# A change to a kernel

A Trainium2 kernel in raw Bass. Each change is traced through the code before it is run; then its result is given, and at the end why.

## The inputs

From the reference program:

~~~python
kernel_name = 'mk_decoder_preln_d2_seqx_r8_6fa470'
~~~

The reference program's inputs, by name, type and shape:

~~~text
x: float32 [16, 64, 128]
ctx_768: float32 [16, 64, 96]
mask_BxS2_bk0: bool [16, 64]
L0_attn_qkv_kernel: float32 [128, 384]
L0_attn_qkv_bias: float32 [1, 384]
L0_xattn_Wq: float32 [128, 128]
L0_xattn_bq: float32 [128]
L0_xattn_Wk: float32 [96, 128]
L0_xattn_bk: float32 [128]
L0_xattn_Wv: float32 [96, 128]
L0_xattn_bv: float32 [128]
L0_ffn_gate_w: float32 [8, 128]
L0_ffn_w1: float32 [8, 128, 128]
L0_ffn_b1: float32 [8, 128]
L0_ffn_w2: float32 [8, 128, 128]
L0_ffn_b2: float32 [8, 128]
L0_ffn_w3: float32 [8, 128, 128]
L0_ffn_b3: float32 [8, 128]
L0_ffn_sw1: float32 [128, 128]
L0_ffn_sb1: float32 [128]
L0_ffn_sw2: float32 [128, 128]
L0_ffn_sb2: float32 [128]
L0_ffn_sw3: float32 [128, 128]
L0_ffn_sb3: float32 [128]
L1_attn_A: float32 [32, 32]
L1_attn_B: float32 [32, 128]
L1_attn_C: float32 [128, 32]
L1_attn_gamma: float32 [128]
L1_attn_beta: float32 [128]
L1_xattn_W_q: float32 [128, 512]
L1_xattn_W_k: float32 [96, 512]
L1_xattn_W_v: float32 [96, 512]
L1_xattn_W_o: float32 [512, 128]
L1_xattn_b_o: float32 [128]
L1_ffn_Wg: float32 [128, 8]
L1_ffn_W1: float32 [8, 128, 256]
L1_ffn_W2: float32 [8, 256, 128]
~~~

## The kernel

This version passes the check below. Parts that the changes do not touch are left out, as marked.

~~~python
import concourse.bass as bass
from concourse import mybir
from contextlib import ExitStack
def decoder_kernel(nc: bass.Bass, w, out):
    fp32 = mybir.dt.float32
    bf16 = mybir.dt.bfloat16
    int32 = mybir.dt.int32
    uint8 = mybir.dt.uint8
    ALU = mybir.AluOpType
    ACT = mybir.ActivationFunctionType
    AX = mybir.AxisListType
    B, S, D = w["x"].shape
    DC = w["ctx_768"].shape[2]
    P = 128
    NT = B * S // P
    N = B * S
    HALF = N // 2
    EPS = 1e-5
# ... lines 19 to 26 stand in the diff
    XATTN1_SCALE = DH1 ** -0.5
    NHP = H1 // 2
    E0 = 8
# ... lines 30 to 32 left out
    NS = 32
# ... lines 34 to 40 left out
    HT = NT // 2
    HB = B // 2
    ctx = ExitStack()
    with ctx:
        def sb(name, shape, dt=fp32):
            return ctx.enter_context(nc.sbuf_tensor(name, shape, dt))
        def sem(name):
            return ctx.enter_context(nc.semaphore(name))
        def per_row(ap, n):
            return ap.unsqueeze(2).broadcast_to([ap.shape[0], ap.shape[1], n])
        def per_col(ap, n):
            return ap.unsqueeze(1).broadcast_to([ap.shape[0], n, ap.shape[1]])
        bank = [ctx.enter_context(nc.psum_tensor(f"bank{i}", [P, 512], fp32)) for i in range(8)]
        X = sb("X", [P, NT, D])
        XN = sb("XN", [P, NT, D])
        XT = sb("XT", [P, N])
# ... lines 57 to 63 left out
        ident = sb("ident", [P, P])
        perm = sb("perm", [P, P], bf16)
        causal = sb("causal", [P, NPAIR, S], bf16)
        onesb = sb("onesb", [P, P], bf16)
        trib = sb("trib", [P, P], bf16)
# ... lines 69 to 75 stand in the diff
        Wv0 = sb("Wv0", [DC, D])
        bv0 = sb("bv0", [P, D])
# ... lines 78 to 98 left out
        KH = Wb[:, 0:N].rearrange("p (c n t) -> p n c t", c=CH, t=GT)
        VH = Wb[:, N:2 * N].rearrange("p (c n t) -> p n c t", c=CH, t=GT)
        QA = Wb[:, 2 * N:4 * N].rearrange("p (n g a) -> p n g a", g=2, a=S)
        masku = sb("masku", [P, N], uint8)
        maskf = sb("maskf", [P, N])
        maskrow = sb("maskrow", [1, N], bf16)
# ... lines 105 to 130 stand in the diff
        E0s = QKVT[:, 1, :]
# ... lines 132 to 150 left out
        add = sb("add", [P, E1], int32)
# ... lines 152 to 157 left out
        qkv_d = [nc.dram_tensor(f"{name}_scratch", [P, N], fp32).ap() for name in ("q", "k", "v")]
        o_d = nc.dram_tensor("o_scratch", [2, P, HALF], fp32).ap()
        def pair_of(name):
            return [sem(f"{name}_a"), sem(f"{name}_b")]
        ld_x = pair_of("ld_x")
        ld_ctx = sem("ld_ctx")
        ld_vecs = sem("ld_vecs")
# ... lines 165 to 174 left out
        c_fill = sem("c_fill")
# ... lines 176 to 181 stand in the diff
        l_root = pair_of("l_root")
        xt_psum = pair_of("xt_psum")
        xt_ready = pair_of("xt_ready")
        prep_psum = sem("prep_psum")
        prep_act = sem("prep_act")
        v0_psum = sem("v0_psum")
        v0_ready = sem("v0_ready")
        mask_ready = sem("mask_ready")
        kv_psum = sem("kv_psum")
        kv_ready = sem("kv_ready")
        kv_dve = sem("kv_dve")
        pow_psum = sem("pow_psum")
        pow_ready = sem("pow_ready")
        p_psum = pair_of("p_psum")
        k_copied = sem("k_copied")
        q_copied = sem("q_copied")
        v_copied = sem("v_copied")
# ... lines 199 to 203 left out
        ld_vh = sem("ld_vh")
# ... lines 205 to 221 stand in the diff
        o_dve = pair_of("o_dve")
# ... lines 223 to 229 stand in the diff
        b_sub = pair_of("b_sub")
# ... lines 231 to 233 left out
        b_trc = pair_of("b_trc")
        b_pv = pair_of("b_pv")
        b_added = pair_of("b_added")
# ... lines 237 to 281 left out
        def half(h):
            return slice(h * HALF, (h + 1) * HALF)
        def tiles(h):
            return slice(h * HT, (h + 1) * HT)
# ... lines 286 to 290 left out
        POWER_OF = {1: (A2, ((A1T, A1), (A1, A1T))), 2: (A4, ((A2T, A2), (A1, A2T), (A2, A2T))),
                    3: (A8, ((A4T, A4), (A4, A4T))), 4: (A16, ((A8T, A8), (A4, A8T), (A8, A8T))),
# ... lines 293 to 299 stand in the diff
            return tile[:, HB:B, :].rearrange("p n (c t) -> p n c t", t=GT)
        SEARCH = BITS // STEP
        @block.sync
        def _(sp):
# ... lines 304 to 315 left out
            sp.dma_start(Wk0[:, :], w["L0_xattn_Wk"]).then_inc(ld_x0, 16)
            sp.dma_start(Wv0[:, :], w["L0_xattn_Wv"]).then_inc(ld_x0, 16)
            sp.dma_start(Wq0[:, :], w["L0_xattn_Wq"]).then_inc(ld_x0, 16)
# ... lines 319 to 331 stand in the diff
            store(2, v_copied, st_v)
# ... lines 333 to 346 left out
            for h in range(2):
                sp.wait_ge(o_act[h], 1)
                sp.wait_ge(o_dve[h], 1)
                sp.dma_start(o_d[h, :, :].rearrange("(c e) (b s) -> e b c s", e=HD, s=S)
                             .rearrange("e b c s -> (e b) c s"), OT2).then_inc(st_o[h], 16)
# ... lines 352 to 359 stand in the diff
                                     ).then_inc(ld_f1, 16)
            for k, (b, t0, n) in enumerate(LAST[:-1]):
                sp.wait_ge(m_done, k + 1)
# ... lines 363 to 365 left out
        def _(pool):
# ... lines 367 to 386 left out
            nc.gpsimd.memset(trib[:, :], 1.0).then_inc(c_fill, 1)
# ... lines 388 to 430 stand in the diff
                    pool.wait_ge(b_added[h], 1)
# ... lines 432 to 537 left out
            weigh_probs(6)
# ... lines 539 to 545 stand in the diff
            def fill(n):
# ... lines 547 to 557 left out
            def keys_values1(j):
                h, i = j // 8, (j % 8) // 2
                if j == 0:
                    pe.wait_ge(ld_x0, 80)
                    pe.wait_ge(mask_ready, 2)
                    pe.wait_ge(pow_ready, 1)
                    pe.wait_ge(q_copied, 1)
# ... lines 565 to 571 stand in the diff
                    pe.wait_ge(f_h, 2 * (E0 + 1))
                if j >= 12:
                    pe.wait_ge(kv_ready, j - 5)
# ... lines 575 to 580 left out
            pe.wait_ge(c_warm, 1)
# ... lines 582 to 588 stand in the diff
            pe.wait_ge(c_wp, 1)
            pe.wait_ge(prep_act, 1)
# ... lines 591 to 612 left out
            def values0(h):
                pe.wait_ge(q_copied, 2)
                pe.wait_ge(v_copied, 2)
                for t in range(HT):
                    last = mm(bank[6 + h][:, t * P:(t + 1) * P], CTXT[:, (HT * h + t) * P:(HT * h + t + 1) * P],
# ... lines 618 to 711 stand in the diff
                pe.wait_ge(b_trc[h], 1)
                pe.wait_ge(v0_ready, 2)
# ... lines 714 to 720 stand in the diff
                pe.wait_ge(xt_ready[h], 3)
# ... lines 722 to 919 left out
            keys_values1(2)
# ... lines 921 to 984 stand in the diff
            weigh_values(15)
# ... lines 986 to 1141 left out
        def _(act):
# ... lines 1143 to 1147 left out
            for q in range(BQ):
                act.dma_start(Apow[q * NS:(q + 1) * NS, 0, q * NS:(q + 1) * NS], w["L1_attn_A"]
                              ).then_inc(ld_ssm, 16)
# ... lines 1151 to 1160 stand in the diff
            def by_head(bank_i):
                return bank[bank_i][:, :].rearrange("p (n h t) -> p n h t", h=CH, t=GT)
# ... lines 1163 to 1175 stand in the diff
            def ssm_operands():
                act.wait_ge(prep_psum, 4)
                act.wait_ge(c_fill, 4)
                AF(BT[:, :], bank[2][:, 0:NS], ACT.Copy)
                for q in range(BQ):
                    rows = slice(q * NS, (q + 1) * NS)
# ... lines 1182 to 1186 left out
            def keys_values1(j):
                h, i = j // 8, (j % 8) // 2
                act.wait_ge(kv_psum, j + 1)
                dst = K1T[:, i, half(h)] if j % 2 == 0 else V1[:, HT * h + i, :]
                AF(dst, bank[kv_bank(j)][:, :], ACT.Copy).then_inc(kv_ready, 1)
            def widen_keys(a):
                act.wait_ge(c_heads, 1)
                act.wait_ge(ld_kh, 16)
                AF(early(KB[:, a, :, :]), KH[:, 0:HB, :, :], ACT.Copy, scale=pairs[:, a:a + 1]).then_inc(kb_early, 1)
# ... lines 1196 to 1214 stand in the diff
                AF(Apow[:, first:first + n, :], bank[7][:, 0:n * P].rearrange("p (a n) -> p a n", a=n), ACT.Copy
                   ).then_inc(pow_ready, 1)
            def exponentials(n):
                act.wait_ge(a_sub, n + 1)
                AF(Es[:, n % 3, :], Es[:, n % 3, :], ACT.Exp, scale=ATTN_SCALE).then_inc(a_exp, 1)
            def copy_probs(n):
# ... lines 1221 to 1227 stand in the diff
                    act.wait_ge(st_o[0], 16)
                for part in range(2 if h == 1 else 1):
                    act.wait_ge(o_psum[h], part + 1)
# ... lines 1231 to 1249 stand in the diff
            def gate_copy(h):
                act.wait_ge(g_combt[h], 1)
                AF(combT[:, half(h)], bank[7][0:E0 + 1, :], ACT.Copy).then_inc(g_combc[h], 1)
# ... lines 1253 to 1308 left out
# ... lines 1309 to 1365 stand in the diff
# ... lines 1366 to 1485 left out
        def _(dve):
            V = nc.vector
            steps = [0]
            def then(ins):
                steps[0] += 1
                ins.then_inc(v_step, 1)
                dve.wait_ge(v_step, steps[0])
# ... lines 1493 to 1505 left out
            def ln_apply(n, h):
                dve.wait_ge(l_root[h], n + 1 if n < 4 else n + 2)
                if n >= 1:
                    dve.wait_ge(xt_ready[h], n)
                for t in range(h * HT, (h + 1) * HT):
                    V.tensor_scalar(XN[:, t, :], X[:, t, :], mv[:, t, 0:1], rs[:, 0, t:t + 1], ALU.subtract, ALU.mult
                                    ).then_inc(xn_ready[h], 1)
# ... lines 1513 to 1530 left out
# ... lines 1531 to 1545 stand in the diff
                dve.wait_ge(mask_ready, 1)
                dve.wait_ge(prep_act, 3)
                V.tensor_tensor(CTXTM, CTXT[:, :], CTXTM, ALU.mult).then_inc(mask_ready, 1)
# ... lines 1549 to 1560 left out
            def widen_keys(a):
                dve.wait_ge(c_heads, 1)
                dve.wait_ge(ld_kh, 16)
                V.tensor_scalar(early(KB[:, a, :, :]), KH[:, 0:HB, :, :], pairs[:, a:a + 1], None, ALU.mult
                                ).then_inc(kb_early, 1)
            def widen_queries():
                dve.wait_ge(ld_qh, 16)
                V.tensor_scalar(early(QA[:, :, 0, :]), QH[:, 0:HB, :, :], evens[:, 0:1], None, ALU.mult).then_inc(qa_early, 1)
            def value_blocks(g):
                dve.wait_ge(v2_psum, g + 1)
# ... lines 1571 to 1601 stand in the diff
                for g2 in range(2):
                    last = V.tensor_copy(
                        OT2[:, :, S // 2:S].rearrange("p c (q g t) -> p q g c t", q=4, g=2)[:, :, g2, :, :],
                        bank[7][0:S, :].rearrange("p (q g c t) -> p q g c t", q=4, g=2, c=CH)[:, :, g2, :, :])
# ... lines 1606 to 1616 stand in the diff
            def cross0_prob(h):
# ... lines 1618 to 1620 left out
                then(V.reciprocal(sm[:, NT + h, 2, 0:4], sm[:, NT + h, 1, 0:4]))
# ... lines 1622 to 1628 stand in the diff
# ... lines 1629 to 1767 left out
            def add_last():
                e = E1 - 1
                for k, (b, t0, n) in enumerate(LAST):
                    dve.wait_ge(m_down, 2 * e + k + 1)
                    for t in range(t0, t0 + n):
                        last = V.scalar_tensor_tensor(X[:, t, :], bank[b][:, (t - t0) * P:(t - t0 + 1) * P],
                                                      rt[:, 9, t, e:e + 1], X[:, t, :], ALU.mult, ALU.add)
# ... lines 1775 to 1826 stand in the diff
# ... lines 1827 to 1944 left out
~~~

## The check

Each version is built for the chip and then run in the instruction-level simulator with its race detector on. The run must end, and the outputs must be finite and agree with the reference within bounds. A version can fail by a data race, a semaphore race, a deadlock, NaN or inf, wrong values, a read of memory that it has not written, or a refusal by the build. The simulator fills memory that was never written with NaN and refuses most reads of bytes that still belong to an earlier tile. The race detector takes semaphore waits and drains, with what follows from them, as order. Queue order serves between TensorE's matmuls and transposes, except in the row-tile case below; on another engine it does not order a compute instruction's write after an earlier compute instruction's read, whatever the distance. It also counts as data races, when nothing orders them, two engines on one PSUM bank and 32-partition quadrant, reads included; two matmuls from different row tiles of one tiling mode into one bank and quadrant; and two Pool instructions in which different Q7 cores both read or both write the same 16 partitions, the cores being counted from each operand's start partition. A wait on an engine's compute instruction covers its earlier compute instructions. Most reads of SBUF or PSUM bytes last written under another tensor's name are refused, padding included.

## Change 1, to the kernel above

~~~diff
--- before.py
+++ after.py
@@ -19,8 +19,10 @@
     CH, HD = 16, 8
     GT = S // CH
     NPAIR = S // (2 * GT)
-    VW = 2 * HD + 1
-    VN = 2 * VW
+    VW = HD + 1
+    NP4 = 4
+    NM = B // 2
+    NU = B
     ATTN_SCALE = 1.0 / (2.0 * D) ** 0.5
     XATTN0_SCALE = 1.0 / float(D) ** 0.5
     H1, DH1 = 8, 64
@@ -69,7 +71,7 @@
         em8 = sb("em8", [P, NT, E0])
         jconst = sb("jconst", [P, NC, E1], int32)
         vecs = sb("vecs", [31, P])
-        cols = sb("cols", [P, 31])
+        cols = sb("cols", [P, 34])
         Wp = sb("Wp", [P, 3, D])
         Wq0 = sb("Wq0", [P, D])
         Wk0 = sb("Wk0", [DC, D])
@@ -105,26 +107,27 @@
         CTXTM = maskf[0:DC, :]
         QKVT = sb("QKVT", [P, 3, N])
         big = sb("big", [P, 16 * N])
-        KB = big[:, 8 * N:].rearrange("p (a n k) -> p a n k", a=NPAIR, k=S)
+        KB = big[:, 8 * N:12 * N].rearrange("p (a n k) -> p a n k", a=NP4, k=S)
         K1T = big[:, 0:4 * N].rearrange("p (a n) -> p a n", n=N)
         V1 = big[:, 4 * N:8 * N].rearrange("p (t n) -> p t n", t=NT)
         ys = big[:, 8 * N:].rearrange("p (e t d) -> p e t d", e=E1, d=D)
+        VD = big[:, 13 * N:14 * N].rearrange("p (n c t) -> p n c t", c=CH, t=GT)
+        biases = big[0:3, 14 * N:14 * N + P]
         V2 = sb("V2", [P, CH, S])
         QH = V2[:, :, :].rearrange("p c s -> p (c s)").rearrange("p (c n t) -> p n c t", c=CH, t=GT)
-        VB = B * NPAIR * VW
+        VB = NM * CH * 2 * VW
         VP = VB
-        att = sb("att", [P, VP + 2 * N])
-        Vb = att[:, 0:VB].rearrange("p (b q r v) -> p b q r v", b=B, r=2, v=VW)
+        att = sb("att", [P, 4 * N])
+        Vb = att[:, 0:VB].rearrange("p (m h n v) -> p m h n v", m=NM, n=2, v=VW)
         Opos = att[:, VP:VP + N].rearrange("p (h a e b) -> p h a e b", h=2, a=NPAIR, e=HD)
-        VD = att[:, VP:VP + 2 * N].rearrange("p (n r a) -> p n r a", r=2, a=S)
-        OT2 = att[0:S, VP + N:VP + 2 * N].rearrange("p (c s) -> p c s", s=S)
+        OT2 = big[0:S, 12 * N:13 * N].rearrange("p (c s) -> p c s", s=S)
         OT = sb("OT", [P, N])
-        pairs = sb("pairs", [P, NPAIR])
+        pairs = sb("pairs", [P, NP4])
         evens = sb("evens", [P, 2])
-        mx0 = sb("mx0", [P, B, NPAIR])
+        mx0 = sb("mx0", [P, NU, NPAIR])
         Es = sb("Es", [P, 3, 512])
         PTs = sb("PTs", [P, 2, 512])
-        rO = sb("rO", [P, B, NPAIR])
+        rO = sb("rO", [P, NU, NPAIR])
         K0T = sb("K0T", [P, N])
         V0 = sb("V0", [P, NT, D])
         Q0T = QKVT[:, 0, :]
@@ -176,6 +179,9 @@
         c_heads = sem("c_heads")
         c_wp = sem("c_wp")
         c_misc = sem("c_misc")
+        c_bias = sem("c_bias")
+        vd_early = sem("vd_early")
+        vd_late = sem("vd_late")
         v_step = sem("v_step")
         xn_ready = pair_of("xn_ready")
         l_var = pair_of("l_var")
@@ -205,17 +211,17 @@
         kb_early = sem("kb_early")
         kb_late = sem("kb_late")
         qa_early = sem("qa_early")
-        vd_pool = sem("vd_pool")
-        vd_act = sem("vd_act")
         v2_psum = sem("v2_psum")
         vb_act = sem("vb_act")
         vb_dve = sem("vb_dve")
         a_scores = sem("a_scores")
+        a_max = sem("a_max")
         a_sub = sem("a_sub")
         a_exp = sem("a_exp")
         a_tr = sem("a_tr")
         a_trc = sem("a_trc")
         a_pv = sem("a_pv")
+        a_inv = sem("a_inv")
         a_norm = sem("a_norm")
         o_psum = pair_of("o_psum")
         o_act = pair_of("o_act")
@@ -223,7 +229,6 @@
         st_o = pair_of("st_o")
         ld_o = pair_of("ld_o")
         x_psum = pair_of("x_psum")
-        x_added = pair_of("x_added")
         b_q = pair_of("b_q")
         b_qc = pair_of("b_qc")
         b_scores = pair_of("b_scores")
@@ -293,7 +298,7 @@
                     5: (A32T, ((A16, A16T),)), 6: (A48T, ((A16, A32T),))}
         SHIFTS = (((1, A1T), (2, A2T), (3, A3T)), ((4, A4T), (8, A8T), (12, A12T)), ((16, A16T), (32, A32T), (48, A48T)))
         def kv_bank(j):
-            return 2 + j % 4 if j < 4 else 1 + j % 2 if j < 8 else j % 4
+            return 2 + j % 4 if j < 4 else j % 2 if j < 8 else j % 4
         def early(tile):
             return tile[:, 0:HB, :].rearrange("p n (c t) -> p n c t", t=GT)
         def late(tile):
@@ -319,13 +324,13 @@
             sp.dma_start(Wk1[:, :], w["L1_xattn_W_k"]).then_inc(ld_x0, 16)
             sp.dma_start(Wv1[:, :], w["L1_xattn_W_v"]).then_inc(ld_x0, 16)
             def by_head(s):
-                return qkv_d[s].rearrange("(c e) (h x) -> e h c x", e=HD, x=S).rearrange("e h c x -> (e h) c x")
+                return qkv_d[s].rearrange("(h e) (c x) -> e c h x", e=HD, x=S).rearrange("e c h x -> (e c) h x")
             def store(s, copied, stored):
                 sp.wait_ge(copied, 2)
-                sp.dma_start(qkv_d[s], QKVT[:, s, :]).then_inc(stored, 16)
+                sp.dma_start(by_head(s), QKVT[:, s, :].rearrange("p (h x) -> p h x", x=S)).then_inc(stored, 16)
             def load(s, stored, dst, loaded):
                 sp.wait_ge(stored, 16)
-                sp.dma_start(dst.rearrange("p (c x) -> p c x", x=S), by_head(s)).then_inc(loaded, 16)
+                sp.dma_start(dst, qkv_d[s]).then_inc(loaded, 16)
             store(1, k_copied, st_k)
             store(0, q_copied, st_q)
             load(1, st_k, Wb[:, 0:N], ld_kh)
@@ -352,8 +357,8 @@
                 sp.wait_ge(st_o[h], 16)
                 sp.dma_start(OT[:, half(h)], o_d[h, :, :]).then_inc(ld_o[h], 16)
                 if h == 0:
-                    sp.wait_ge(a_scores, B)
-                    sp.wait_ge(v2_psum, 4)
+                    sp.wait_ge(a_scores, NU)
+                    sp.wait_ge(v2_psum, 2)
                     sp.dma_start(W1b, w["L1_ffn_W1"].rearrange("e d f -> d e f")).then_inc(ld_f1, 16)
                     for e in range(E1):
                         sp.dma_start(W2b[:, e, :, :], w["L1_ffn_W2"][e, :, :].rearrange("(k p) d -> p k d", p=P)
@@ -388,43 +393,42 @@
             nc.gpsimd.iota(jconst[:, :, :], pattern=[[1, NC], [0, E1]], base=1, channel_multiplier=0).then_inc(c_misc, 1)
             nc.gpsimd.memset(onesb[:, :], 1.0).then_inc(c_misc, 1)
             pool.wait_ge(c_ident, 1)
-            nc.gpsimd.tensor_copy(perm[:, :].rearrange("k (g c t) -> k g c t", g=2, c=CH),
-                                  ident[:, :].rearrange("k (g t c) -> k g c t", g=2, c=CH)).then_inc(c_misc, 1)
+            for u2 in range(2):
+                rows = slice(u2 * S, (u2 + 1) * S)
+                for g2 in range(2):
+                    nc.gpsimd.tensor_copy(perm[rows, g2 * S:(g2 + 1) * S].rearrange("k (c t) -> k c t", c=CH),
+                                          ident[rows, rows].rearrange("k (t c) -> k c t", c=CH)).then_inc(c_misc, 1)
             for e in range(E0):
                 nc.gpsimd.memset(em8[:, :, e], float(e - E0)).then_inc(c_misc, 1)
             nc.gpsimd.memset(comb[:, :, E0], 1.0).then_inc(c_misc, 1)
             pool.wait_ge(c_fill, 4)
             for g2 in range(2):
-                pool.wait_ge(c_misc, 4 + E0 + g2)
+                pool.wait_ge(c_misc, 7 + E0 + g2)
                 part = causal[g2 * S:(g2 + 1) * S, :, :].rearrange("p a (c t) -> p a c t", t=GT)
                 nc.gpsimd.affine_select(out=part, in_=part, compare_op=ALU.is_ge, fill=-1.0e38, base=0,
                                         pattern=[[0, NPAIR], [-1, CH], [-CH, GT]], channel_multiplier=1).then_inc(c_misc, 1)
-            pool.wait_ge(c_misc, 4 + E0 + 2)
+            pool.wait_ge(c_misc, 7 + E0 + 2)
             nc.gpsimd.affine_select(out=trib[:, :], in_=trib[:, :], compare_op=ALU.is_gt, fill=0.0, base=0,
                                     pattern=[[1, P]], channel_multiplier=-1).then_inc(c_misc, 1)
             for p2 in range(2):
-                pool.wait_ge(c_misc, 4 + E0 + 3 + p2)
-                nc.gpsimd.memset(Vb[p2 * S:(p2 + 1) * S, :, :, p2, 2 * HD], 1.0).then_inc(c_misc, 1)
-            pool.wait_ge(c_misc, 4 + E0 + 2 + 1 + 2)
+                pool.wait_ge(c_misc, 7 + E0 + 3 + p2)
+                nc.gpsimd.memset(Vb[p2 * S:(p2 + 1) * S, :, :, p2, HD], 1.0).then_inc(c_misc, 1)
+            pool.wait_ge(c_misc, 7 + E0 + 2 + 1 + 2)
             pool.wait_ge(c_heads, 1)
             pool.wait_ge(ld_kh, 16)
-            nc.gpsimd.tensor_scalar(early(KB[:, NPAIR - 1, :, :]), KH[:, 0:HB, :, :],
-                                    pairs[:, NPAIR - 1:NPAIR], None, ALU.mult).then_inc(kb_early, 1)
-            pool.wait_ge(kb_early, NPAIR)
             def widen_keys(a):
                 nc.gpsimd.tensor_scalar(late(KB[:, a, :, :]), KH[:, HB:B, :, :], pairs[:, a:a + 1], None, ALU.mult
                                         ).then_inc(kb_late, 1)
                 pool.wait_ge(kb_late, a + 1)
-            pool.wait_ge(ld_vh, 16)
-            nc.gpsimd.tensor_copy(VD[:, :, 0, :].rearrange("p n (c t) -> p n c t", t=GT), VH).then_inc(vd_pool, 1)
-            pool.wait_ge(vd_pool, 1)
-            for a in range(NPAIR):
+            for a in range(NP4):
                 widen_keys(a)
             pool.wait_ge(ld_qh, 16)
             for g2 in range(2):
                 nc.gpsimd.tensor_scalar(late(QA[:, :, g2, :]), QH[:, HB:B, :, :], evens[:, g2:g2 + 1], None, ALU.mult
                                         ).then_inc(kb_late, 1)
-                pool.wait_ge(kb_late, NPAIR + 1 + g2)
+                pool.wait_ge(kb_late, NP4 + 1 + g2)
+            pool.wait_ge(ld_vh, 16)
+            nc.gpsimd.tensor_copy(VD[:, HB:B, :, :], VH[:, HB:B, :, :]).then_inc(vd_late, 1)
             def add_part(h, e, t):
                 i = (E0 + 1) * h + e
                 if e == 0 and t == 0:
@@ -539,7 +543,7 @@
             weigh_probs(7)
             root(6, 0)
             root(6, 1)
-        C_MISC = 4 + E0 + 2 + 1 + 2
+        C_MISC = 7 + E0 + 2 + 1 + 2
         @block.tensor
         def _(pe):
             mm = nc.tensor.matmul
@@ -565,7 +569,7 @@
                     pe.wait_ge(v_copied, 1)
                     pe.wait_ge(k_copied, 2)
                 if j == 4:
-                    pe.wait_ge(a_sub, 15)
+                    pe.wait_ge(a_sub, 14)
                 if 6 <= j < 8:
                     pe.wait_ge(kv_ready, j - 3)
                 if j == 8:
@@ -582,7 +586,10 @@
             fill(16)
             pe.wait_ge(c_ident, 1)
             pe.wait_ge(ld_vecs, 128)
-            nc.tensor.transpose(bank[4][:, 0:31], vecs[:, :], ident[0:31, 0:31]).then_inc(prep_psum, 1)
+            pe.wait_ge(c_bias, 1)
+            nc.tensor.transpose(bank[4][:, 0:31], vecs[:, :], ident[0:31, 0:31])
+            nc.tensor.transpose(bank[4][:, 31:34], biases[:, :], ident[0:3, 0:3]
+                                ).then_inc(prep_psum, 1)
             transpose_xn(0, 0, 0)
             fill(3)
             transpose_xn(0, 1, 1)
@@ -618,94 +625,106 @@
                               Wv0[:, :], start=True, stop=True)
                 last.then_inc(v0_psum, 1)
             def transpose_values(g):
-                if g == 0:
-                    pe.wait_ge(vd_pool, 1)
-                    pe.wait_ge(vd_act, 1)
-                if g == 2:
-                    pe.wait_ge(v0_ready, 2)
+                pe.wait_ge(v0_ready, 2)
+                pe.wait_ge((vd_early, vd_late)[g], 1)
                 for i in range(4):
-                    last = nc.tensor.transpose(bank[4 + g][:, i * P:(i + 1) * P],
-                                               VD[:, 4 * g + i, :, :].rearrange("p r a -> p (r a)"), ident[:, :])
+                    n = 2 * (4 * g + i)
+                    last = nc.tensor.transpose(bank[6 + g][:, i * P:(i + 1) * P], VD[:, n:n + 2, :, :].rearrange("p n c t -> p (n c t)"), ident[:, :])
                 last.then_inc(v2_psum, 1)
-            def scores(n):
-                if n == 0:
+            def scores(m):
+                if m == 0:
                     pe.wait_ge(c_misc, C_MISC)
                     pe.wait_ge(prep_act, 5)
-                    pe.wait_ge(pow_ready, 1)
-                if n == 2:
+                if m == 1:
                     pe.wait_ge(kv_ready, 2)
                     pe.wait_ge(kv_dve, 2)
-                if n == HB:
-                    pe.wait_ge(kb_late, NPAIR + 2)
-                if n >= 3:
-                    pe.wait_ge(a_sub, n - 2)
-                dst = bank[n % 3]
-                mm(dst[:, :], perm[:, :], causal[:, :, :].rearrange("p a k -> p (a k)"), start=True, stop=False)
-                if n == 0:
-                    pe.wait_ge(kb_early, NPAIR)
+                if m == NM // 2:
+                    pe.wait_ge(kb_late, NP4 + 2)
+                if m >= 2:
+                    pe.wait_ge(a_sub, 2 * m - 2)
+                for u2 in range(2):
+                    rows = slice(u2 * S, (u2 + 1) * S)
+                    mm(bank[2 * (m % 2) + u2][:, :], perm[rows, :], causal[rows, :, :].rearrange("p a k -> p (a k)"),
+                       start=True, stop=False, skip_group_check=True)
+                if m == 0:
+                    pe.wait_ge(kb_early, NP4)
                     pe.wait_ge(qa_early, 2)
-                mm(dst[:, :], QA[:, n, :, :].rearrange("p g a -> p (g a)"), KB[:, :, n, :], start=False, stop=True).then_inc(a_scores, 1)
-            def transpose_probs(n):
-                pe.wait_ge(a_exp, n + 1)
-                if n >= 1:
-                    pe.wait_ge(a_trc, n)
-                for p4 in range(4):
-                    last = nc.tensor.transpose(bank[3][:, p4 * P:(p4 + 1) * P],
-                                               Es[:, n % 3, p4 * P:(p4 + 1) * P], ident[:, :])
+                for n2 in range(2):
+                    for u2 in range(2):
+                        rows, n = slice(u2 * S, (u2 + 1) * S), 2 * m + n2
+                        dst = bank[2 * (m % 2) + u2][:, :].rearrange("p (a n k) -> p a n k", n=2, k=S)
+                        last = mm(dst[:, :, n2, :], QA[rows, n, :, :].rearrange("p g a -> p (g a)"), KB[rows, :, n, :],
+                                  start=False, stop=True, skip_group_check=True)
+                        if n2 == 1:
+                            last.then_inc(a_scores, 1)
+            def transpose_probs(u):
+                pe.wait_ge(a_exp, u + 1)
+                if u >= 1:
+                    pe.wait_ge(a_trc, u)
+                else:
+                    pe.wait_ge(kv_ready, 2)
+                for p4 in range(NP4):
+                    last = nc.tensor.transpose(bank[4][:, p4 * P:(p4 + 1) * P],
+                                               Es[:, u % 3, p4 * P:(p4 + 1) * P], ident[:, :])
                 last.then_inc(a_tr, 1)
-            def weigh_values(n):
-                pe.wait_ge(a_trc, n + 1)
-                if n == 0:
-                    pe.wait_ge(vb_act, 4)
-                    pe.wait_ge(vb_dve, 4)
-                if n >= 2:
-                    pe.wait_ge(a_norm, n - 1)
-                for p4 in range(4):
-                    first = (4 * n + p4) * 2 * VW
-                    last = mm(bank[4 + n % 2][:, p4 * VN:(p4 + 1) * VN],
-                              PTs[:, n % 2, p4 * P:(p4 + 1) * P], att[:, first:first + VN], start=True, stop=True)
+            def weigh_values(u):
+                pe.wait_ge(a_trc, u + 1)
+                if u == 0:
+                    pe.wait_ge(vb_act, 2)
+                if u == HB:
+                    pe.wait_ge(vb_dve, 2)
+                if u >= 2:
+                    pe.wait_ge(a_norm, u - 1)
+                if u == 9:
+                    pe.wait_ge(o_act[0], 1)
+                for p4 in range(NP4):
+                    for g2 in range(2):
+                        head = (u % 2) * 2 * NP4 + 2 * p4 + g2
+                        last = mm(bank[5 + u % 2][g2 * S:(g2 + 1) * S, p4 * 2 * VW:(p4 + 1) * 2 * VW],
+                                  PTs[:, u % 2, p4 * P + g2 * S:p4 * P + (g2 + 1) * S],
+                                  Vb[:, u // 2, head, :, :].rearrange("p n v -> p (n v)"), start=True, stop=True)
                 last.then_inc(a_pv, 1)
             def outputs_by_feature(h):
                 pe.wait_ge(a_norm, HB * (h + 1))
                 if h == 0:
                     pe.wait_ge(pow_ready, 1 + len(POWER_OF))
                 for pair in range(NPAIR):
-                    last = nc.tensor.transpose(bank[((6, 7), (0, 3))[h][pair // 4]][0:S, (pair % 4) * P:(pair % 4 + 1) * P],
+                    last = nc.tensor.transpose(bank[((6, 7), (2, 3))[h][pair // 4]][0:S, (pair % 4) * P:(pair % 4 + 1) * P],
                                                Opos[:, h, pair, :, :].rearrange("p e b -> p (e b)"), ident[:, :])
                     if pair % 4 == 3:
                         last.then_inc(o_psum[h], 1)
             def power(r):
                 pe.wait_ge(pow_ready, r)
                 if r == 1:
-                    pe.wait_ge(vb_dve, 4)
+                    pe.wait_ge(vb_dve, 2)
                 for k, (a, b) in enumerate(POWER_OF[r][1]):
                     last = mm(bank[7][:, k * P:(k + 1) * P], Apow[:, a, :], Apow[:, b, :], start=True, stop=True)
                 last.then_inc(pow_psum, 1)
             def outputs_by_token(h):
                 pe.wait_ge(ld_o[h], 16)
                 if h == 0:
-                    pe.wait_ge(o_act[0], 1)
+                    pe.wait_ge(o_dve[0], 1)
                 else:
-                    pe.wait_ge(b_added[0], 1)
+                    pe.wait_ge(a_norm, NU)
                 for t in range(HT):
-                    last = nc.tensor.transpose(bank[6][:, t * P:(t + 1) * P],
+                    last = nc.tensor.transpose(bank[7 - h][:, t * P:(t + 1) * P],
                                                OT[:, (h * HT + t) * P:(h * HT + t + 1) * P], ident[:, :])
                 last.then_inc(x_psum[h], 1)
             def cross0_q(h):
                 pe.wait_ge(xt_ready[h], 2)
-                mm(bank[6][:, :], Wq0[:, :], XT[:, half(h)], start=True, stop=True).then_inc(b_q[h], 1)
+                mm(bank[7 - h][:, :], Wq0[:, :], XT[:, half(h)], start=True, stop=True).then_inc(b_q[h], 1)
             def cross0_scores(h):
                 pe.wait_ge(b_qc[h], 1)
                 pe.wait_ge(prep_act, 5)
                 for i in range(HB):
                     u, o, r, b = i // 4, (i // 2) % 2, i % 2, h * HB + i
-                    last = mm(bank[6][o * S:(o + 1) * S, (2 * u + r) * S:(2 * u + r + 1) * S],
+                    last = mm(bank[7 - h][o * S:(o + 1) * S, (2 * u + r) * S:(2 * u + r + 1) * S],
                               Q0T[:, b * S:(b + 1) * S], K0T[:, b * S:(b + 1) * S], start=True, stop=True)
                 last.then_inc(b_scores[h], 1)
             def cross0_transpose(h):
                 pe.wait_ge(b_prob[h], 1)
                 for u in range(2):
-                    last = nc.tensor.transpose(bank[6][:, u * P:(u + 1) * P],
+                    last = nc.tensor.transpose(bank[7 - h][:, u * P:(u + 1) * P],
                                                E0s[:, h * HALF + u * P:h * HALF + (u + 1) * P], ident[:, :])
                 last.then_inc(b_tr[h], 1)
             def cross0_values(h):
@@ -714,7 +733,7 @@
                 for i in range(HB):
                     u, o, r, t = i // 4, (i // 2) % 2, i % 2, i // 2
                     first = h * HALF + 2 * P + u * P + o * S
-                    last = mm(bank[6][r * S:(r + 1) * S, t * P:(t + 1) * P], E0s[r * S:(r + 1) * S, first:first + S],
+                    last = mm(bank[7 - h][r * S:(r + 1) * S, t * P:(t + 1) * P], E0s[r * S:(r + 1) * S, first:first + S],
                               V0[r * S:(r + 1) * S, h * HT + t, :], start=True, stop=True)
                 last.then_inc(b_pv[h], 1)
             def gate(h):
@@ -921,64 +940,54 @@
             keys_values1(3)
             scores(0)
             scores(1)
+            transpose_values(0)
+            transpose_probs(0)
+            transpose_probs(1)
             scores(2)
+            weigh_values(0)
+            transpose_probs(2)
+            weigh_values(1)
+            transpose_values(1)
+            transpose_probs(3)
             scores(3)
-            transpose_values(0)
-            transpose_values(1)
-            transpose_values(2)
-            transpose_probs(0)
-            scores(4)
-            transpose_probs(1)
-            transpose_values(3)
-            scores(5)
-            scores(6)
-            transpose_probs(2)
-            weigh_values(0)
-            power(1)
-            weigh_values(1)
-            transpose_probs(3)
             weigh_values(2)
             transpose_probs(4)
+            weigh_values(3)
+            power(1)
             power(2)
-            scores(7)
-            weigh_values(3)
-            power(3)
             transpose_probs(5)
+            scores(4)
             weigh_values(4)
             transpose_probs(6)
+            weigh_values(5)
+            power(3)
+            transpose_probs(7)
             power(4)
-            scores(8)
-            weigh_values(5)
-            scores(9)
+            scores(5)
+            weigh_values(6)
+            transpose_probs(8)
             power(5)
-            transpose_probs(7)
-            weigh_values(6)
             weigh_values(7)
             power(6)
-            transpose_probs(8)
+            transpose_probs(9)
+            scores(6)
+            weigh_values(8)
             outputs_by_feature(0)
-            scores(10)
-            scores(11)
-            scores(12)
-            transpose_probs(9)
-            scores(13)
             transpose_probs(10)
-            weigh_values(8)
+            transpose_probs(11)
+            scores(7)
             weigh_values(9)
-            transpose_probs(11)
+            weigh_values(10)
+            transpose_probs(12)
             outputs_by_token(0)
-            scores(14)
-            scores(15)
-            weigh_values(10)
             weigh_values(11)
-            transpose_probs(12)
+            transpose_probs(13)
             transpose_xn(1, 0, 7)
-            transpose_probs(13)
             cross0_q(0)
             weigh_values(12)
             cross0_scores(0)
+            transpose_probs(14)
             weigh_values(13)
-            transpose_probs(14)
             transpose_probs(15)
             weigh_values(14)
             cross0_transpose(0)
@@ -1151,10 +1160,13 @@
                 act.dma_start(Cn[:, q, :], w["L1_attn_C"]).then_inc(ld_ssm, 16)
             act.dma_start(Bn[:, :], w["L1_attn_B"]).then_inc(ld_ssm, 16)
             act.wait_ge(ld_qkv, 16)
-            AF(Wp[:, :, :].rearrange("d s (c e) -> d c s e", e=HD),
+            AF(Wp[:, :, :].rearrange("d s (e c) -> d c s e", e=HD),
                Wqkv[:, :].rearrange("d (c s e) -> d c s e", s=3, e=HD), ACT.Copy).then_inc(c_wp, 1)
+            act.wait_ge(ld_vecs, 128)
+            AF(biases[:, :].rearrange("s (e c) -> s e c", c=CH), vecs[0:3, :].rearrange("s (c e) -> s e c", e=HD), ACT.Copy
+               ).then_inc(c_bias, 1)
             act.wait_ge(prep_psum, 1)
-            AF(cols[:, :], bank[4][:, 0:31], ACT.Copy).then_inc(prep_act, 1)
+            AF(cols[:, :], bank[4][:, 0:34], ACT.Copy).then_inc(prep_act, 1)
             copy_xt(0, 0, 0)
             copy_xt(0, 1, 1)
             act.wait_ge(prep_act, 1)
@@ -1163,13 +1175,13 @@
             def head_rows(s, h):
                 return QKVT[:, s, :].rearrange("p (h n t) -> p n h t", h=CH, t=GT)[:, h * HB:(h + 1) * HB, :, :]
             act.wait_ge(p_psum[0], 1)
-            AF(head_rows(1, 0), by_head(2), ACT.Identity, bias=cols[:, 1:2]).then_inc(k_copied, 1)
+            AF(head_rows(1, 0), by_head(2), ACT.Identity, bias=cols[:, 32:33]).then_inc(k_copied, 1)
             act.wait_ge(p_psum[1], 1)
-            AF(head_rows(1, 1), by_head(5), ACT.Identity, bias=cols[:, 1:2]).then_inc(k_copied, 1)
+            AF(head_rows(1, 1), by_head(5), ACT.Identity, bias=cols[:, 32:33]).then_inc(k_copied, 1)
             act.wait_ge(p_psum[0], 3)
-            AF(head_rows(2, 0), by_head(4), ACT.Identity, bias=cols[:, 2:3]).then_inc(v_copied, 1)
+            AF(head_rows(2, 0), by_head(4), ACT.Identity, bias=cols[:, 33:34]).then_inc(v_copied, 1)
             act.wait_ge(p_psum[1], 3)
-            AF(head_rows(2, 1), by_head(7), ACT.Identity, bias=cols[:, 2:3]).then_inc(v_copied, 1)
+            AF(head_rows(2, 1), by_head(7), ACT.Identity, bias=cols[:, 33:34]).then_inc(v_copied, 1)
             def context(h):
                 act.wait_ge(prep_psum, 2 + h)
                 AF(CTXT[:, half(h)], bank[h][0:DC, :], ACT.Copy).then_inc(prep_act, 1)
@@ -1196,19 +1208,16 @@
             def widen_queries():
                 act.wait_ge(ld_qh, 16)
                 AF(early(QA[:, :, 1, :]), QH[:, 0:HB, :, :], ACT.Copy, scale=evens[:, 1:2]).then_inc(qa_early, 1)
-            def widen_values():
+            def align_values():
                 act.wait_ge(ld_vh, 16)
-                AF(VD[:, :, 1, :].rearrange("p n (c t) -> p n c t", t=GT), VH, ACT.Copy).then_inc(vd_act, 1)
+                AF(VD[:, 0:HB, :, :], VH[:, 0:HB, :, :], ACT.Copy).then_inc(vd_early, 1)
             def value_blocks(g):
                 act.wait_ge(v2_psum, g + 1)
                 act.wait_ge(c_misc, C_MISC)
                 for r in range(2):
                     rows = slice(r * S, (r + 1) * S)
-                    for g2 in range(2):
-                        last = AF(Vb[rows, 4 * g:4 * g + 4, :, r, g2 * HD:(g2 + 1) * HD],
-                                  bank[4 + g][rows, :].rearrange("p (n e q r g) -> p n q r g e", n=4, e=HD, r=2, g=2
-                                                                 )[:, :, :, r, g2, :], ACT.Copy)
-                    last.then_inc(vb_act, 1)
+                    AF(Vb[rows, 4 * g:4 * g + 4, :, r, 0:HD],
+                       bank[6 + g][rows, :].rearrange("p (m h e) -> p m h e", m=4, e=HD), ACT.Copy).then_inc(vb_act, 1)
             def power(r):
                 act.wait_ge(pow_psum, r)
                 first, n = POWER_OF[r][0], len(POWER_OF[r][1])
@@ -1221,7 +1230,7 @@
                 act.wait_ge(a_tr, n + 1)
                 if n >= 2:
                     act.wait_ge(a_pv, n - 1)
-                AF(PTs[:, n % 2, :], bank[3][:, :], ACT.Copy).then_inc(a_trc, 1)
+                AF(PTs[:, n % 2, :], bank[4][:, :], ACT.Copy).then_inc(a_trc, 1)
             def outputs_by_feature(h):
                 act.wait_ge(o_psum[h], 1)
                 if h == 1:
@@ -1231,19 +1240,19 @@
                     for g2 in range(2):
                         last = AF(OT2[:, :, part * (S // 2):(part + 1) * (S // 2)].rearrange(
                             "p c (q g t) -> p q g c t", q=4, g=2)[:, :, g2, :, :],
-                            bank[((6, 7), (0, 3))[h][part]][0:S, :].rearrange(
+                            bank[((6, 7), (2, 3))[h][part]][0:S, :].rearrange(
                                 "p (q g c t) -> p q g c t", q=4, g=2, c=CH)[:, :, g2, :, :], ACT.Copy)
                     last.then_inc((o_act, o_dve)[part][h], 1)
             def cross0_q(h):
                 act.wait_ge(b_q[h], 1)
-                AF(Q0T[:, half(h)], bank[6][:, :], ACT.Identity, bias=cols[:, 3:4]).then_inc(b_qc[h], 1)
+                AF(Q0T[:, half(h)], bank[7 - h][:, :], ACT.Identity, bias=cols[:, 3:4]).then_inc(b_qc[h], 1)
             def cross0_exp(h):
                 act.wait_ge(b_sub[h], 1)
                 e = E0s[:, h * HALF:h * HALF + 2 * P]
                 AF(e, e, ACT.Exp, scale=XATTN0_SCALE).then_inc(b_exp[h], 1)
             def cross0_copy(h):
                 act.wait_ge(b_tr[h], 1)
-                AF(E0s[:, h * HALF + 2 * P:(h + 1) * HALF], bank[6][:, 0:2 * P], ACT.Copy).then_inc(b_trc[h], 1)
+                AF(E0s[:, h * HALF + 2 * P:(h + 1) * HALF], bank[7 - h][:, 0:2 * P], ACT.Copy).then_inc(b_trc[h], 1)
             def gate_exp(h):
                 act.wait_ge(g_sub[h], 1)
                 AF(rt[:, 1, tiles(h), :], rt[:, 1, tiles(h), :], ACT.Exp).then_inc(g_exp[h], 1)
@@ -1309,57 +1318,55 @@
             context(1)
             ssm_operands()
             keys0(0)
-            widen_keys(4)
-            widen_keys(5)
-            widen_keys(6)
+            widen_keys(0)
+            widen_keys(1)
             keys0(1)
             widen_queries()
-            widen_values()
             keys_values1(0)
             keys_values1(2)
+            align_values()
             exponentials(0)
             exponentials(1)
+            value_blocks(0)
+            copy_probs(0)
             exponentials(2)
-            copy_probs(0)
-            value_blocks(0)
-            value_blocks(2)
             copy_probs(1)
             exponentials(3)
+            copy_probs(2)
             exponentials(4)
-            copy_probs(2)
-            power(1)
+            copy_probs(3)
             exponentials(5)
-            copy_probs(3)
             copy_probs(4)
             exponentials(6)
+            power(1)
             power(2)
+            copy_probs(5)
+            exponentials(7)
+            copy_probs(6)
+            exponentials(8)
             power(3)
-            copy_probs(5)
-            copy_probs(6)
+            copy_probs(7)
             power(4)
-            exponentials(7)
-            exponentials(8)
+            exponentials(9)
+            copy_probs(8)
             power(5)
-            copy_probs(7)
+            exponentials(10)
             power(6)
-            exponentials(9)
-            outputs_by_feature(0)
-            copy_probs(8)
-            exponentials(10)
             copy_probs(9)
             exponentials(11)
+            outputs_by_feature(0)
+            copy_probs(10)
             exponentials(12)
-            copy_probs(10)
+            copy_probs(11)
             exponentials(13)
-            copy_probs(11)
             copy_probs(12)
+            exponentials(14)
+            copy_probs(13)
             copy_xt(1, 0, 7)
             cross0_q(0)
-            copy_probs(13)
-            exponentials(14)
             exponentials(15)
+            copy_probs(14)
             cross0_exp(0)
-            copy_probs(14)
             copy_probs(15)
             cross0_copy(0)
             outputs_by_feature(1)
@@ -1531,15 +1538,15 @@
             for h in range(2):
                 ln_apply(0, h)
             dve.wait_ge(c_ident, 1)
-            heads = ident[:, :].rearrange("p (e a g) -> p e a g", e=HD, g=2)
-            then(V.tensor_reduce(pairs[:, :], heads.rearrange("p e a g -> p a e g"), AX.XY, ALU.add))
-            V.tensor_reduce(evens[:, :], heads.rearrange("p e a g -> p g e a"), AX.XY, ALU.add).then_inc(c_heads, 1)
+            then(V.tensor_reduce(pairs[:, :], ident[:, :].rearrange("p (u a x) -> p a u x", u=2, a=NP4), AX.XY, ALU.add))
+            V.tensor_reduce(evens[:, :], ident[:, :].rearrange("p (y g e) -> p g y e", g=2, e=HD), AX.XY, ALU.add
+                            ).then_inc(c_heads, 1)
             for h in range(2):
                 dve.wait_ge(prep_act, 1)
                 dve.wait_ge(p_psum[h], 2)
                 V.tensor_scalar(QKVT[:, 0, :].rearrange("p (h n t) -> p n h t", h=CH, t=GT)[:, h * HB:(h + 1) * HB, :, :],
                                 bank[3 + 3 * h][:, :].rearrange("p (n h t) -> p n h t", h=CH, t=GT),
-                                cols[:, 0:1], None, ALU.add).then_inc(q_copied, 1)
+                                cols[:, 31:32], None, ALU.add).then_inc(q_copied, 1)
             def mask_context():
                 dve.wait_ge(ld_bv, 32)
                 V.tensor_copy(maskf[:, :], masku[:, :]).then_inc(mask_ready, 1)
@@ -1571,31 +1578,32 @@
                 dve.wait_ge(c_misc, C_MISC)
                 for r in range(2):
                     rows = slice(r * S, (r + 1) * S)
-                    for g2 in range(2):
-                        last = V.tensor_copy(Vb[rows, 4 * g:4 * g + 4, :, r, g2 * HD:(g2 + 1) * HD],
-                                             bank[4 + g][rows, :].rearrange("p (n e q r g) -> p n q r g e", n=4, e=HD, r=2,
-                                                                            g=2)[:, :, :, r, g2, :])
-                    last.then_inc(vb_dve, 1)
-            def normalise(n):
-                dve.wait_ge(a_pv, n + 1)
-                o = bank[4 + n % 2][:, 0:4 * VN].rearrange("p (q v) -> p q v", q=4)[:, :, 0:2 * VW]
-                o = o.rearrange("p q (r v) -> p q r v", r=2)
-                then(V.reciprocal(rO[:, n, :].rearrange("p (q r) -> p q r", r=2), o[:, :, :, 2 * HD]))
-                inv = rO[:, n, :].rearrange("p (q r) -> p q r", r=2)
-                for g2 in range(2):
-                    rows = slice(g2 * S, (g2 + 1) * S)
-                    last = V.tensor_tensor(
-                        Opos[rows, n // HB, :, :, n % HB].rearrange("p (q r) e -> p q r e", r=2),
-                        o[rows, :, :, g2 * HD:(g2 + 1) * HD],
-                        inv[rows, :, :].unsqueeze(3).broadcast_to([S, 4, 2, HD]), ALU.mult)
-                last.then_inc(a_norm, 1)
-            def subtract_max(n):
-                dve.wait_ge(a_scores, n + 1)
-                s = bank[n % 3][:, :].rearrange("p (a s) -> p a s", s=S)
-                then(V.tensor_reduce(mx0[:, n, :], s, AX.X, ALU.max))
-                if n >= 3:
-                    dve.wait_ge(a_tr, n - 2)
-                V.tensor_tensor(Es[:, n % 3, :].rearrange("p (a s) -> p a s", s=S), s, per_row(mx0[:, n, :], S),
+                    V.tensor_copy(Vb[rows, 4 * g:4 * g + 4, :, r, 0:HD],
+                                  bank[6 + g][rows, :].rearrange("p (m h e) -> p m h e", m=4, e=HD)).then_inc(vb_dve, 1)
+            def weights(u):
+                return bank[5 + u % 2][:, 0:NP4 * 2 * VW].rearrange("p (a n v) -> p a n v", n=2, v=VW)
+            def inverse(u):
+                dve.wait_ge(a_pv, u + 1)
+                V.reciprocal(rO[:, u, :].rearrange("p (a n) -> p a n", n=2), weights(u)[:, :, :, HD]).then_inc(a_inv, 1)
+            def normalise(u):
+                dve.wait_ge(a_inv, u + 1)
+                m, u2 = u // 2, u % 2
+                first = 2 * (m % (NM // 2))
+                V.tensor_tensor(
+                    Opos[:, m // (NM // 2), u2 * NP4:(u2 + 1) * NP4, :, first:first + 2].rearrange("p a e n -> p a n e"),
+                    weights(u)[:, :, :, 0:HD],
+                    rO[:, u, :].rearrange("p (a n) -> p a n", n=2).unsqueeze(3).broadcast_to([P, NP4, 2, HD]), ALU.mult
+                    ).then_inc(a_norm, 1)
+            def row_max(u):
+                dve.wait_ge(a_scores, u + 1)
+                V.tensor_reduce(mx0[:, u, :], bank[u % 4][:, :].rearrange("p (a s) -> p a s", s=S), AX.X, ALU.max
+                                ).then_inc(a_max, 1)
+            def subtract_max(u):
+                dve.wait_ge(a_max, u + 1)
+                if u >= 3:
+                    dve.wait_ge(a_tr, u - 2)
+                V.tensor_tensor(Es[:, u % 3, :].rearrange("p (a s) -> p a s", s=S),
+                                bank[u % 4][:, :].rearrange("p (a s) -> p a s", s=S), per_row(mx0[:, u, :], S),
                                 ALU.subtract).then_inc(a_sub, 1)
             def outputs_by_feature(h):
                 dve.wait_ge(o_psum[h], 2)
@@ -1606,11 +1614,11 @@
                 last.then_inc(o_dve[h], 1)
             def add_attention(h):
                 dve.wait_ge(x_psum[h], 1)
-                then(V.tensor_tensor(X[:, tiles(h), :], bank[6][:, :].rearrange("p (t d) -> p t d", d=D),
+                then(V.tensor_tensor(X[:, tiles(h), :], bank[7 - h][:, :].rearrange("p (t d) -> p t d", d=D),
                                      X[:, tiles(h), :], ALU.add))
             def cross0_sub(h):
                 dve.wait_ge(b_scores[h], 1)
-                s = bank[6][:, 0:2 * P].rearrange("p (a s) -> p a s", s=S)
+                s = bank[7 - h][:, 0:2 * P].rearrange("p (a s) -> p a s", s=S)
                 e = E0s[:, h * HALF:h * HALF + 2 * P].rearrange("p (a s) -> p a s", s=S)
                 then(V.tensor_reduce(sm[:, NT + h, 0, 0:4], s, AX.X, ALU.max))
                 V.tensor_tensor(e, s, per_row(sm[:, NT + h, 0, 0:4], S), ALU.subtract).then_inc(b_sub[h], 1)
@@ -1622,7 +1630,7 @@
                 V.tensor_tensor(e, e, per_row(sm[:, NT + h, 2, 0:4], S), ALU.mult).then_inc(b_prob[h], 1)
             def cross0_add(h):
                 dve.wait_ge(b_pv[h], 1)
-                V.tensor_tensor(X[:, tiles(h), :], bank[6][:, :].rearrange("p (t d) -> p t d", d=D),
+                V.tensor_tensor(X[:, tiles(h), :], bank[7 - h][:, :].rearrange("p (t d) -> p t d", d=D),
                                 X[:, tiles(h), :], ALU.add).then_inc(b_added[h], 1)
                 dve.wait_ge(b_added[h], 1)
             def gate_sub(h):
@@ -1775,52 +1783,81 @@
                     last.then_inc(m_done, 1)
             mask_context()
             cross0_v()
-            widen_keys(0)
-            widen_keys(1)
             widen_keys(2)
             widen_keys(3)
             widen_queries()
             values1(1)
             values1(3)
+            row_max(0)
+            row_max(1)
             subtract_max(0)
             subtract_max(1)
+            row_max(2)
+            row_max(3)
             subtract_max(2)
             subtract_max(3)
+            row_max(4)
+            inverse(0)
+            subtract_max(4)
+            normalise(0)
+            row_max(5)
+            inverse(1)
+            subtract_max(5)
+            normalise(1)
             value_blocks(1)
-            value_blocks(3)
-            subtract_max(4)
-            subtract_max(5)
-            normalise(0)
+            row_max(6)
+            inverse(2)
             subtract_max(6)
-            normalise(1)
             normalise(2)
+            row_max(7)
+            inverse(3)
+            subtract_max(7)
             normalise(3)
+            row_max(8)
+            inverse(4)
+            subtract_max(8)
+            normalise(4)
             mask_row()
-            normalise(4)
-            subtract_max(7)
-            subtract_max(8)
+            row_max(9)
+            inverse(5)
+            subtract_max(9)
             normalise(5)
-            subtract_max(9)
+            row_max(10)
+            inverse(6)
+            subtract_max(10)
             normalise(6)
+            row_max(11)
+            inverse(7)
+            subtract_max(11)
             normalise(7)
+            row_max(12)
+            inverse(8)
+            subtract_max(12)
+            normalise(8)
             outputs_by_feature(0)
-            subtract_max(10)
-            subtract_max(11)
-            subtract_max(12)
+            row_max(13)
+            inverse(9)
             subtract_max(13)
-            normalise(8)
             normalise(9)
+            row_max(14)
+            inverse(10)
+            subtract_max(14)
+            normalise(10)
             add_attention(0)
             ln_moments(1, 0)
-            subtract_max(14)
-            ln_apply(1, 0)
-            normalise(10)
+            row_max(15)
+            inverse(11)
             subtract_max(15)
             normalise(11)
+            ln_apply(1, 0)
+            inverse(12)
+            inverse(13)
             normalise(12)
+            normalise(13)
             cross0_sub(0)
             cross0_prob(0)
-            normalise(13)
+            inverse(14)
+            inverse(15)
             normalise(14)
             normalise(15)
             cross0_add(0)
~~~

### Trace

1. Hunks in order.
- Constants: `VW` = 9, `NP4` = 4, `NM` = B/2, `NU` = B. The loops run units 0 to 15, so B = 16, NM = 8, HB = 8. With `NPAIR` = 8 in `pair // 4` over two banks and `Es` 512 wide, S = 64, GT = 4, N = 1024.
- `cols` widens to 34 columns.
- `KB` shrinks to `big[:, 8N:12N]`; `VD`, `OT2` and the new `biases` move into `big`; `att` is 4N; `Vb` is re-laid.
- New semaphores `c_bias`, `vd_early`, `vd_late`, `a_max`, `a_inv`; `vd_pool`, `vd_act`, `x_added` go.
- `kv_bank` for j = 4..7 becomes `j % 2`.
- `by_head` moves from the load to the store.
- W1b waits: `a_scores` NU, `v2_psum` 2.
- Pool: four `perm` copies, `c_misc` counts +3, `VD` late copy.
- PE: bias transpose; `scores` split into two row halves on banks `2*(m%2)+u2`; probabilities via bank 4; `weigh_values` on banks 5, 6; value transposes on banks 6, 7; cross0 on `bank[7 - h]`; new order.
- ACT: `Wp` layout, `biases`, bias columns, `align_values`, new order.
- DVE: `pairs`, `evens`, `row_max`, `inverse`, new order.

2. Space in `att`. VB = 8·16·2·9 = 2304; `Opos` covers 2304..3328, inside 4096. The old size was 16·8·17 + 2048 = 4224, so `att` shrinks.

3. `c_misc`. Increments: iota 1, `onesb` 2, four `perm` copies 6, eight `em8` 14, `comb` 15 = 7 + E0. Causal 17, `trib` 18, `Vb` memsets 20 = `C_MISC`. The counts agree.

4. The new `perm` copies, u2 = 0, g2 = 0 and 1. Both read `ident[0:64, 0:64]` and write `perm[0:64, ...]`, with no wait between them. Both operands start at partition 0, so the same cores touch the same 16 partitions. For u2 = 1 the operands start at partition 64, so by the check's counting cores 0 to 3 serve partitions 64..127. Those partitions are touched only by the two u2 = 1 copies, with the same cores. The pairs among the four are clean.

5. Do the u2 = 1 copies conflict with other Pool accesses of partitions 64..127? The rule concerns different cores on "the same 16 partitions". `ident` is written earlier, and `pool.wait_ge(c_ident, 1)` stands before the copies and covers that. The `onesb` memset, from partition 0, writes partitions 64..127 of another tensor, unawaited; the `em8` memsets follow unawaited. Read literally by partition only, the rule would hit these; read by bytes, the tensors are disjoint. The Trainium skill's page GPSIMD Engine Reference describes the hazard as stale bytes written by a different core, which is a matter of shared bytes. This stays a residual risk.

6. Bank 4 and the bias transpose. ACT writes `biases` after `ld_vecs` 128 and increments `c_bias`; PE waits `c_bias` 1, transposes, increments `prep_psum`; ACT copies 34 columns. Rows 0:3 of `big[14N:14N+128]` are fully written first. Closed by `pe.wait_ge(c_bias, 1)`.

7. Score banks. `scores(m)` writes banks 0,1 for even m and 2,3 for odd m; row half u2 always owns its own bank, so two row tiles never share one. `a_scores` gains 2 per m, unit u = 2m + u2 in bank u % 4. `scores(2)` waits `a_sub` 2, the subtracts of units 0, 1; `scores(7)` waits 12, covering units 10, 11 in banks 2, 3. The removed `pow_ready` 1 wait is still met in `keys_values1(0)`, earlier on PE. `scores(1)` waits `kv_ready` 2 and `kv_dve` 2 for banks 2..5.

8. Bank 6, first users. `transpose_values(0)` writes bank 6 after `v0_ready` 2; ACT `value_blocks(0)` reads it; `weigh_values(0)` waits `vb_act` 2, and `weigh_values(1)` on bank 6 follows. Bank 5 at `weigh_values(0)` is free by `kv_dve` 2. Bank 7: `transpose_values(1)`, DVE `value_blocks(1)`, `power(1)` waits `vb_dve` 2.

9. Bank 6 around `outputs_by_feature(0)`. It waits `a_norm` 8, so `normalise(7)` has left bank 6. ACT reads bank 6, and `weigh_values(9)` waits `o_act[0]`. Bank 7 waits `pow_ready` 7; `outputs_by_token(0)` waits `o_dve[0]`. Then `transpose_xn(1, 0, 7)` and `cross0_q(0)` both use bank 7; `cross0_q` waits `xt_ready[0]` 2, which by name is ACT's `copy_xt(1, 0, 7)`, whose body is left out.

10. `outputs_by_feature(1)` writes banks 2, 3 after `a_norm` 16; `subtract_max(15)` precedes `normalise(15)` on DVE and is covered. `keys_values1(4)` writes bank 0 after `a_sub` 14, covering units 12 and 13, so banks 0 and 1 are both free. `outputs_by_token(1)` writes bank 6 after `a_norm` 16. The later use of banks 6, 7 beside the h = 1 cross0 chain is left out.

11. `cross0_values(0)` writes one bank from row tiles r = 0, 1, but into partitions 0:64 and 64:128, different quadrants, which the check's rule does not count.

12. `Es` slot u % 3: `subtract_max(u)` waits `a_tr` u−2, the transpose of unit u−3. `PTs` waits `a_pv` n−1. `rO`, `mx0` reads wait `a_inv`, `a_max`.

13. Deadlock trace. DVE `subtract_max(3)` needs `transpose_probs(0)`, which needs `exponentials(0)`, issued after `align_values`. `subtract_max(4)` needs `scores(2)` and `a_tr` 2, both before `weigh_values(0)`. PE `transpose_values(0)` precedes ACT `value_blocks(0)`. DVE `value_blocks(1)` needs `transpose_values(1)`, behind `weigh_values(1)`, needing `copy_probs(1)` only. PE `power(2)` needs ACT `power(1)`, behind `copy_probs(4)` (`transpose_probs(4)`, `a_pv` 3, both earlier) and `exponentials(6)`; `subtract_max(6)` needs `scores(3)`, `inverse(2)`, `a_tr` 4, all earlier on PE. `power(3)` needs ACT `power(2)`, earlier than `copy_probs(5)`. `power(4)` needs ACT `power(3)`, behind `exponentials(8)`: `scores(4)`, `a_tr` 6, earlier. `power(5)` needs ACT `power(4)` behind `copy_probs(7)`; `power(6)` needs `power(5)` behind `exponentials(9)`, `copy_probs(8)` (`a_pv` 7, `weigh_values(6)`, earlier). `outputs_by_feature(0)` needs ACT `power(6)` behind `exponentials(10)`, and `normalise(7)` behind `subtract_max(11)` (`a_tr` 9), all earlier. `weigh_values(9)` needs ACT's copy, behind `exponentials(11)`. `ln_apply(1, 0)` follows `normalise(11)`; `weigh_values(11)` precedes `transpose_xn(1, 0, 7)`. No cycle appears.

14. Values. The feature order is (e c), p = e·16 + c. The store's SBUF partition is (e, c) with free (h, x), h = 16 chunks of 64; the DRAM row is h·8 + e, column c·64 + x. `head_rows` lays free as (h n t), so after loading, partition = (chunk h, e), free = (c, n t). `pairs` with p = u·64 + a·16 + x and `evens` with g = bit of h match chunk h = u·8 + a·2 + g, and `head = (u%2)·8 + 2·p4 + g2` agrees. The old view `"(h x)"` on columns with c on rows gave partition (e, h); this needs the reference to settle, and the reference body is not printed. The value transpose gives rows (n, c t), columns (h, e), matching `Vb[rows, m, h, r]`.

15. `Vb` unwritten blocks. Rows r hold only block n = r; the matmul reads both blocks on all 128 partitions. The printed memsets write only the ones column, so the off blocks need a zero fill; Pool lines 367 to 386 are left out. The old code had the same need, but its view spanned only 2176 of its columns.

16. Weighing. No printed line shows a certain fault. The riskiest new access is `weigh_values(9)` onto bank 6 against ACT's read, closed by `pe.wait_ge(o_act[0], 1)`. Residual risks are the Pool rule in step 5, `skip_group_check`, and the unseen fill in step 15. The forecast is a pass.

Verdict before the run: it passes the check (chance of passing: 62 in 100).

### Result

The version failed with a data race.

~~~text
RaceCondition: Serialization hazard (Pool instruction with Q7 core 4 writing SBUF partitions 64-79 then Pool instruction with Q7 core 0 writing SBUF partitions 64-79): the earlier instruction is Pool instruction #19 and engine Pool is only synchronized with Pool instructions through #14 when the current instruction issues; two Q7 cores both reading, or both writing, the same 16 SBUF partitions at the same time can corrupt data and hang the Pool engine (seen on trn2 hardware). Make the Pool engine wait for the earlier instruction's completion before it issues the current one.
Earlier instruction:
I-148 :  PL Memset out=[dt.bfloat16@onesb_set:[[128, 128], [1, 128]]] mode=Const constant=16256  update:S[c_misc]++1
Current instruction:
I-152 :  PL TensorCopy out=[dt.bfloat16@perm_set+8192:[[128, 64], [1, 64]]] in=[dt.float32@ident_set+8256:[[128, 64], [1, 16], [16, 4]]]  update:S[c_misc]++1
~~~

## Trying a fix

Step 5 left this open as a residual risk. Pool #19 (I-148), the `onesb` memset, writes partitions 64-79 with core 4; I-152, the first u2 = 1 `perm` copy, with core 0. A repair must supply waits before these copies and before the `em8` memsets.

~~~diff
--- before.py
+++ after.py
@@ -396,7 +396,9 @@
             for u2 in range(2):
                 rows = slice(u2 * S, (u2 + 1) * S)
+                pool.wait_ge(c_misc, 2 + 2 * u2)
                 for g2 in range(2):
                     nc.gpsimd.tensor_copy(perm[rows, g2 * S:(g2 + 1) * S].rearrange("k (c t) -> k c t", c=CH),
                                           ident[rows, rows].rearrange("k (t c) -> k c t", c=CH)).then_inc(c_misc, 1)
+            pool.wait_ge(c_misc, 6)
             for e in range(E0):
                 nc.gpsimd.memset(em8[:, :, e], float(e - E0)).then_inc(c_misc, 1)
~~~

The `iota` and `onesb` bring `c_misc` to 2, and each pair of copies adds 2, so the waits for 2, 4 and 6 count only increments of earlier Pool instructions and cannot deadlock. They separate the copies that start at partition 64 from the full-height instructions on both sides. No total changes, and the later causal and `Vb` instructions already wait. The remaining risk is a second fault in the reworked banks, the zero fill or the head order. Chance of passing: 72 in 100.

The patched version passed the check.

The run confirms that the added waits close the reported pair, and no second fault showed; the patched version was not run on a chip. The patch cures the fault and keeps the four copies. It gives up some Pool overlap, and the wait for 2 before the u2 = 0 copies is more than needed, since the wait for 4 also covers `onesb`. No run tested the wait for 6 alone.

## Why change 1 failed

The rule that decides the case is the check's: two Pool instructions whose different Q7 cores both write, or both read, the same 16 partitions need a wait or an explicit drain between them, whatever the tensors. In the passing kernel the same unawaited memset was harmless, because a single `perm[:, :]` copy from partition 0 used the same cores. The message reports the harm, corrupt data and a hung Pool engine, as seen on trn2 hardware.

The trace in hindsight. Step 5 found the pair and let it go: "Read literally by partition only, the rule would hit these; read by bytes, the tensors are disjoint." It leaned towards shared bytes, although the check's text names only cores and partitions, and it put the skill page's different hazard, a stale read, in its place. Step 16 then ranked this as residual. Its "No printed line shows a certain fault" is false: the `onesb` memset and the u2 = 1 copies are both printed, and no wait between them covers the memset.

The passing code showed the stricter reading. `pool.wait_ge(c_misc, 4 + E0 + 3 + p2)` stands before each `Vb` memset on a partition half, though the instruction ahead writes `trib` or the other half of `Vb`.

Step 4's "Those partitions are touched only by the two u2 = 1 copies" holds among the four copies alone. Step 5 also missed the unawaited `jconst` iota and, by the message's count, the `trib` memset just before it. The counts in steps 2, 3, 7 and 10 recount correctly. The other named risks, `skip_group_check` and the `Vb` fill, stand unchanged in the patched version, which passed.

To carry over. When a change splits a Pool instruction into parts that start at a partition other than 0, list the unawaited Pool instructions before and after it that write partitions it writes, or read partitions it reads, through different Q7 cores, in any tensor. This check demands a completion wait or an explicit drain between the two instructions of each such pair.
